# A change to a kernel

A Trainium2 kernel in raw Bass. Each change is traced through the code before it is run; then its result is given, and at the end why.

## The inputs

From the reference program:

~~~python
kernel_name = 'mk_recurrent_d2_jaxref_r8_80c78b'
~~~

The reference program's inputs, by name, type and shape:

~~~text
L0_attn_x: float32 [1, 1024, 256]
L0_attn_Wq: float32 [256, 256]
L0_attn_bq: float32 [256]
L0_attn_Wk: float32 [256, 256]
L0_attn_bk: float32 [256]
L0_attn_Wv: float32 [256, 256]
L0_attn_bv: float32 [256]
L0_attn_Wo: float32 [256, 256]
L0_attn_bo: float32 [256]
L0_ffn_wq_gate: int32 [704, 256]
L0_ffn_s_gate: float32 [704]
L0_ffn_wq_up: int32 [704, 256]
L0_ffn_s_up: float32 [704]
L0_ffn_wq_down: int32 [256, 704]
L0_ffn_s_down: float32 [256]
L1_attn_Wq: float32 [256, 2048]
L1_attn_Wk: float32 [256, 512]
L1_attn_Wv: float32 [256, 512]
L1_attn_Wo: float32 [2048, 256]
L1_ffn_Wr: float32 [8, 256]
L1_ffn_Wg: float32 [8, 176, 256]
L1_ffn_Wu: float32 [8, 176, 256]
L1_ffn_Wd: float32 [8, 256, 176]
L1_ffn_Wsg: float32 [352, 256]
L1_ffn_Wsu: float32 [352, 256]
L1_ffn_Wsd: float32 [256, 352]
~~~

## The kernel

This version passes the check below. Parts that the changes do not touch are left out, as marked.

~~~python
from contextlib import ExitStack
import numpy as np
import concourse.bass as bass
from concourse import mybir
F32, F32R = mybir.dt.float32, mybir.dt.float32r
F16, BF16, I32 = mybir.dt.float16, mybir.dt.bfloat16, mybir.dt.int32
ALU = mybir.AluOpType
ACT = mybir.ActivationFunctionType
AX = mybir.AxisListType
P = 128
T = 1024
D = 256
NT = T // P
NK = D // P
HALF = 512
NC = T // HALF
# ... lines 17 to 24 left out
KV1, GH1, DH1 = 4, 4, 128
# ... lines 26 to 31 left out
GWCOLS1 = NK * (GH1 * P + P + P)
def chunks_of(i):
    return (i * P + P + HALF - 1) // HALF
def chunks_before(units, tile_of):
    before = [0]
    for u in range(units):
        before.append(before[-1] + chunks_of(tile_of(u)))
# ... lines 39 to 51 left out
    def sem(self, name):
        return self.stack.enter_context(self.nc.semaphore(self.tag + name))
class Count:
    def __init__(self, sem, per):
        self.sem, self.per = sem, per
    def prime(self, eng):
        eng.sem_inc(self.sem, self.per)
    def at(self, g, n):
        return g * self.per + (self.per + n)
def f32(ap):
    return ap.bitcast(F32)
# ... lines 63 to 70 left out
def layer_norm(nc, tag, x_tok, xn_hi, xn_lo, ident, loads, side_jobs=None):
    with Scope(nc, tag) as s:
# ... lines 73 to 82 left out
        sd_done, norm_done = s.sem("ln_sd_done"), s.sem("ln_norm_done")
        xT_ready, hi_done, lo_done = s.sem("ln_xT_ready"), s.sem("ln_hi_done"), s.sem("ln_lo_done")
        with nc.Block() as block:
# ... lines 86 to 95 left out
            def _(dve):
# ... lines 97 to 108 left out
                dve.tensor_tensor(y[:, 1, :], y[:, 0, :], y[:, 0, :], ALU.mult).then_inc(small_done, 1)
                dve.wait_ge(small_done, 3)
                dve.tensor_tensor(y[:, 2, :], y[:, 1, :], ve[:, :], ALU.mult).then_inc(small_done, 1)
                dve.wait_ge(small_done, 4)
                dve.tensor_scalar(y[:, 1, :], y[:, 2, :], -0.5, 1.5, ALU.mult, ALU.add)\
                   .then_inc(small_done, 1)
                dve.wait_ge(small_done, 5)
                dve.tensor_tensor(rstd[:, :], y[:, 0, :], y[:, 1, :], ALU.mult).then_inc(small_done, 1)
                dve.wait_ge(small_done, 6)
                for t in range(NT):
                    dve.tensor_scalar(xn[:, t, :], x_tok[:, t, :], mv[:, t, 0:1], rstd[:, t:t + 1],
                                      ALU.subtract, ALU.mult).then_inc(norm_done, 1)
# ... lines 121 to 129 left out
            def _(pe):
                if loads:
                    pe.wait_ge(loaded, 16 * len(loads))
                for t in range(NT):
                    pe.wait_ge(norm_done, t + 1)
# ... lines 135 to 147 left out
def project0(nc, xn_hi, xn_lo, w_hi, w_lo, bias, rope_c, rope_s, ident, qT, kT, v3):
    QK = 2 * H0 * DH0
    with Scope(nc) as s:
# ... lines 151 to 164 left out
        with nc.Block() as block:
# ... lines 166 to 190 left out
            def _(dve):
                for t in range(NT):
# ... lines 193 to 204 left out
                    def table(tab, lo):
                        v = tab[:, t, :, lo::2] if lo is not None else tab[:, t, :, :]
                        n = DH0 // 2 if lo is not None else DH0
                        return v.unsqueeze(2).broadcast_to([P, 2, H0, n])
                    dve.tensor_tensor(y1, x, table(rope_c, None), ALU.mult).then_inc(rope_step, 1)
                    dve.tensor_tensor(y2[:, :, :, 0::2], x[:, :, :, 1::2], table(rope_s, 0),
                                      ALU.mult).then_inc(rope_step, 1)
                    dve.tensor_tensor(y2[:, :, :, 1::2], x[:, :, :, 0::2], table(rope_s, 1),
                                      ALU.mult).then_inc(rope_step, 1)
                    dve.wait_ge(rope_step, 4 * t + 3)
                    dve.tensor_tensor(rot[:, t % 2, :], t1[:, :], t2[:, :], ALU.add).then_inc(rope_step, 1)
                    for a, z in enumerate((zq, zk)):
                        r = rot[:, t % 2, a * D:a * D + D].rearrange("p (h d) -> p h d", h=H0)\
                            .unsqueeze(2).broadcast_to([P, H0, 2, DH0])
# ... lines 219 to 239 left out
            def _(act):
                for t in range(NT + 1):
                    if t < NT:
# ... lines 243 to 245 left out
                        for a, z in enumerate((zq, zk)):
                            r = rot[:, t % 2, a * D:a * D + D].rearrange("p (h d) -> p h d", h=H0)\
                                .unsqueeze(2).broadcast_to([P, H0, 2, DH0])
# ... lines 249 to 257 left out
def attention0(nc, qT, kT, v3, ident, ident_bf, mask, att):
    PER = 2 * NT * GH0
    tile_of = lambda u: u // GH0 % NT
    before = chunks_before(PER, tile_of)
    CH = before[-1]
    RING = 3
    with Scope(nc) as s:
# ... lines 265 to 267 left out
        prob = s.sb("a0_prob", [P, RING, T], F32)
# ... lines 269 to 272 left out
        rinv = s.sb("a0_rinv", [P, 2, GH0], F32)
# ... lines 274 to 277 left out
        zeroed = s.sem("a0_zeroed")
        staged = [s.sem(f"a0_staged{b}") for b in range(2)]
        scores_ready, max_done, exp_done = s.sem("a0_scores_ready"), s.sem("a0_max_done"), s.sem("a0_exp_done")
        pT_ready, hi_done, lo_done = s.sem("a0_pT_ready"), s.sem("a0_hi_done"), s.sem("a0_lo_done")
        o_ready, o_taken, rinv_done, out_done = (s.sem("a0_o_ready"), s.sem("a0_o_taken"),
                                                 s.sem("a0_rinv_done"), s.sem("a0_out_done"))
        NSTAGE = 2 * (GH0 // 2) + 1 + 1
        with nc.Block() as block:
            @block.sync
            def _(sp):
                sp.wait_ge(zeroed, 4)
# ... lines 289 to 306 left out
            def _(pool):
                for b in range(2):
                    for e in range(2):
                        rows = slice(64 - 64 * e, 128 - 64 * e)
                        pool.memset(f32(qs[b][rows, e::2, :]), 0.0).then_inc(zeroed, 1)
            @block.tensor
            def _(pe):
                with pe.Fori(0, 2, 1) as g:
                    for step in range(PER + 5):
                        if step < PER:
                            u = step
                            i, h, b = tile_of(u), u % GH0, u // (PER // 2)
# ... lines 319 to 321 left out
                            if u >= 2:
                                pe.wait_ge(exp_done, g * PER + (u - 1))
# ... lines 324 to 330 left out
                        if 3 <= step < PER + 3:
                            u = step - 3
                            i = tile_of(u)
                            pe.wait_ge(exp_done, g * PER + (u + 1))
                            for c in range(chunks_of(i)):
# ... lines 336 to 339 left out
                                for j in js:
                                    last = pe.transpose(X[m % 2][:, (j % 4) * P:(j % 4) * P + P],
                                                        prob[:, u % RING, j * P:j * P + P], ident[:, :])
                                last.then_inc(pT_ready, 1)
                        if step >= 5:
                            u = step - 5
                            i, h, b = tile_of(u), u % GH0, u // (PER // 2)
# ... lines 347 to 360 left out
            def _(act):
                with act.Fori(0, 2, 1) as g:
                    for step in range(PER + 3):
                        if 1 <= step < PER + 1:
                            u = step - 1
                            i = tile_of(u)
# ... lines 367 to 370 left out
                            act.activation(prob[:, u % RING, 0:n], S[u % 2][:, 0:n], ACT.Exp,
                                           bias=neg_max[:, u % 8:u % 8 + 1],
                                           accum_out=sums[:, u // GH0 % 4, u % GH0:u % GH0 + 1])\
                               .then_inc(exp_done, 1)
                        if step >= 3:
                            u = step - 3
                            i = tile_of(u)
# ... lines 378 to 387 left out
            def _(dve):
                with dve.Fori(0, 2, 1) as g:
                    for step in range(PER + 9):
                        if step < PER:
                            u = step
                            n = (tile_of(u) + 1) * P
# ... lines 394 to 396 left out
                        if 3 <= step < PER + 3:
                            u = step - 3
                            i = tile_of(u)
# ... lines 400 to 408 left out
                        if step >= 9 and step % GH0 == 1:
# ... lines 410 to 413 left out
                            dve.reciprocal(rinv[:, r % 2, :], sums[:, r % 4, :]).then_inc(rinv_done, 1)
# ... lines 415 to 418 left out
                            dve.wait_ge(rinv_done, g * done + (r + 1))
                            dve.wait_ge(o_taken, g * done + (r + 1))
                            dve.tensor_tensor(
# ... lines 422 to 424 left out
                                rinv[:, r % 2, :].unsqueeze(2).broadcast_to([P, GH0, DH0]),
                                ALU.mult).then_inc(out_done, 1)
def project_out0(nc, att, wo_hi, wo_lo, bo, ident, sT):
    with Scope(nc) as s:
# ... lines 429 to 431 left out
        acc = [s.ps(f"o0_acc{c}", [P, 2 * HALF]) for c in range(NC)]
        aT_ready, hi_done, lo_done, y_ready, y_done = (
            s.sem("o0_aT_ready"), s.sem("o0_hi_done"), s.sem("o0_lo_done"), s.sem("o0_y_ready"), s.sem("o0_y_done"))
        with nc.Block() as block:
            @block.tensor
            def _(pe):
# ... lines 438 to 443 left out
                for c in range(NC):
                    pe.wait_ge(lo_done, NK * (c + 1))
                    sl = slice(c * HALF, c * HALF + HALF)
                    for m in range(NK):
                        three_pass(pe, acc[c][:, m * HALF:m * HALF + HALF],
                                   [(wo_hi[:, k, m * P:m * P + P], wo_lo[:, k, m * P:m * P + P],
# ... lines 450 to 461 left out
            def _(dve):
# ... lines 463 to 471 left out
                for c in range(NC):
                    for m in range(NK):
                        n += 1
                        dve.wait_ge(y_ready, n)
                        dve.tensor_scalar(sT[:, m, c * HALF:c * HALF + HALF],
                                          acc[c][:, m * HALF:m * HALF + HALF],
                                          bo[:, m:m + 1], None, ALU.add).then_inc(y_done, 1)
def gated_ffn(nc, tag, tiles, weights, cols, offset, scales, down_scale, xn_hi, xn_lo, gate_hi, gT,
              side_loads=None, side_jobs=None):
    routed = gate_hi is not None
    with Scope(nc) as s:
# ... lines 483 to 495 left out
        acc = [s.ps(f"{tag}_acc{c}", [P, HALF]) for c in range(NK * NC)]
# ... lines 497 to 504 left out
        zeroed, opened, all_down, g_done = (s.sem(f"{tag}_zeroed"), s.sem(f"{tag}_opened"),
                                            s.sem(f"{tag}_all_down"), s.sem(f"{tag}_g_done"))
        NL = 2 if scales is not None else 1
        passes = tiles // 2
        half = lambda c: slice(c * HALF, c * HALF + HALF)
        def w(t, part, k):
            at = (part * NK + k) * P
            return t[:, at:at + P]
        def down(pe, b, stop):
            for c in range(NC):
                for m in range(NK):
                    cut = slice(m * P, m * P + P)
                    last = three_pass(pe, acc[m * NC + c][:, :],
# ... lines 518 to 520 left out
        with nc.Block() as block:
            @block.sync
            def _(sp):
                sp.dma_start(raw[0][:, :], weights[0, :, :]).then_inc(loaded[0], 16)
                if scales is not None:
# ... lines 526 to 528 left out
                with sp.Fori(0, passes, 1) as g:
                    for b in range(2):
                        n = 1 - b
                        sp.wait_ge(wd_lo_done[n].sem, wd_lo_done[n].at(g, b))
                        sp.dma_start(raw[n][:, :], weights[g * 2 + (b + 1), :, :]).then_inc(loaded[n], 16)
                        if scales is not None:
                            sp.wait_ge(h_done[n].sem, h_done[n].at(g, NC * b))
                            sp.dma_start(sc[n][:, :], scales[g * 2 + (b + 1), :, :]).then_inc(loaded[n], 16)
            @block.gpsimd
            def _(pool):
                for t in (h_hi, h_lo, wd_hi, wd_lo):
                    pool.memset(f32(t[1][:, :]), 0.0).then_inc(zeroed, 1)
# ... lines 541 to 543 left out
            def _(pe):
                pe.wait_ge(zeroed, 4)
                for b in range(2):
                    down_done[b].prime(pe)
                for a in acc:
# ... lines 549 to 551 left out
                with pe.Fori(0, passes, 1) as g:
                    for b in range(2):
# ... lines 554 to 559 left out
                        for c in range(NC):
                            pe.wait_ge(h_done[1 - b].sem, h_done[1 - b].at(g, c + 1 if b else 0))
# ... lines 562 to 570 left out
                        pe.wait_ge(wd_lo_done[1 - b].sem, wd_lo_done[1 - b].at(g, b))
                        pe.wait_ge(h_lo_done[1 - b].sem, h_lo_done[1 - b].at(g, NC * b))
                        down(pe, 1 - b, False).then_inc(down_done[1 - b].sem, 1)
                pe.wait_ge(wd_lo_done[1].sem, wd_lo_done[1].at(passes - 1, 1))
                pe.wait_ge(h_lo_done[1].sem, h_lo_done[1].at(passes - 1, NC))
                down(pe, 1, True).then_inc(all_down, 1)
            @block.scalar
            def _(act):
# ... lines 579 to 583 left out
                with act.Fori(0, passes, 1) as g:
                    for b in range(2):
                        for c in range(NC):
                            act.wait_ge(gate_ready[b], g * NC + (c + 1))
                            act.wait_ge(h_done[1 - b].sem, h_done[1 - b].at(g, c + 1 if b else 0))
                            act.activation(sg[:, c, :], G[c][:, :], ACT.Silu,
                                           **({"scale": sc[b][:, 0:1]} if scales is not None else {}))\
                               .then_inc(silu_done[b], 1)
                            if c == 0:
                                act.wait_ge(down_done[b].sem, down_done[b].at(g, b))
# ... lines 594 to 598 left out
                        for c in range(NC):
                            act.wait_ge(h_done[b].sem, h_done[b].at(g, c + 1))
# ... lines 601 to 603 left out
                for m in range(NK):
                    for c in range(NC):
                        act.activation(gT[:, m, half(c)], acc[m * NC + c][:, :], ACT.Silu,
                                       **({"scale": down_scale[:, m:m + 1]} if down_scale is not None else {}))\
                           .then_inc(g_done, 1)
            @block.vector
            def _(dve):
# ... lines 611 to 618 left out
                with dve.Fori(0, passes, 1) as g:
                    for b in range(2):
                        for c in range(NC):
# ... lines 622 to 629 left out
                            dve.wait_ge(h_hi_done[1 - b].sem, h_hi_done[1 - b].at(g, c + 1 if b else 0))
                            dve.wait_ge(h_lo_done[1 - b].sem, h_lo_done[1 - b].at(g, c + 1 if b else 0))
                            if routed:
                                dve.tensor_tensor(h1[:, c, :], U[c][:, :], sg[:, c, :], ALU.mult)\
# ... lines 634 to 636 left out
                                dve.tensor_tensor(hh[:, c, :], G[c][:, :], h1[:, c, :], ALU.mult)\
                                   .then_inc(h_done[b].sem, 1)
                            else:
                                dve.scalar_tensor_tensor(hh[:, c, :], U[c][:, :], sc[b][:, 1:2], sg[:, c, :],
                                                         ALU.mult, ALU.mult).then_inc(h_done[b].sem, 1)
                        for c in range(NC):
                            dve.wait_ge(h_hi_done[b].sem, h_hi_done[b].at(g, c + 1))
                            dve.tensor_tensor(h_lo[b][:, half(c)], hh[:, c, :], f32(h_hi[b][:, half(c)]),
                                              ALU.subtract).then_inc(h_lo_done[b].sem, 1)
def combine0(nc, xT, sT, gT, ident, x_tok):
    with Scope(nc) as s:
# ... lines 648 to 651 left out
        with nc.Block() as block:
            @block.vector
            def _(dve):
                for c in range(NC):
                    sl = slice(c * HALF, c * HALF + HALF)
                    dve.tensor_tensor(prod[:, :, sl], sT[:, :, sl], gT[:, :, sl], ALU.mult)\
# ... lines 658 to 678 left out
def route1(nc, xn_hi, xn_lo, wr, earlier, ident, gate_hi):
    E = 16
    with Scope(nc) as s:
# ... lines 682 to 692 left out
        wr_hi_done, step, act_step = s.sem("r1_wr_hi_done"), s.sem("r1_step"), s.sem("r1_act_step")
        logits_ready, lt_ready, wt_ready = s.sem("r1_logits_ready"), s.sem("r1_lt_ready"), s.sem("r1_wt_ready")
        zeroed, g_hi_done = s.sem("r1_zeroed"), s.sem("r1_g_hi_done")
        with nc.Block() as block:
            @block.gpsimd
            def _(pool):
                pool.memset(f32(gate_hi[:, :]), 0.0).then_inc(zeroed, 1)
                pool.memset(wt[:, :, E1:E1 + 1], 1.0).then_inc(zeroed, 1)
                pool.memset(wt[:, :, E1 + 1:E], 0.0).then_inc(zeroed, 1)
            @block.scalar
            def _(act):
# ... lines 704 to 710 left out
                act.wait_ge(zeroed, 3)
# ... lines 712 to 716 left out
            def _(pe):
# ... lines 718 to 729 left out
                pe.wait_ge(zeroed, 3)
# ... lines 731 to 735 left out
            def _(dve):
# ... lines 737 to 743 left out
                wide = lambda v: v.unsqueeze(2).broadcast_to([P, NT, E1])
# ... lines 745 to 751 left out
                dve.reciprocal(rank[:, 0, 0:NT], sm[:, :]).then_inc(step, 1)
                done(5)
                dve.tensor_tensor(e[:, 2, :, :], e[:, 1, :, :], wide(rank[:, 0, 0:NT]), ALU.mult)\
                   .then_inc(step, 1)
                done(6)
                this = e[:, 2, :, :].unsqueeze(3).broadcast_to([P, NT, E1, E1])
                other = e[:, 2, :, :].unsqueeze(2).broadcast_to([P, NT, E1, E1])
                c4 = lambda n: cmp[:, n, :, :].rearrange("p t (a b) -> p t a b", a=E1)
                dve.tensor_tensor(c4(0), other, this, ALU.is_gt).then_inc(step, 1)
                dve.tensor_tensor(c4(1), other, this, ALU.is_equal).then_inc(step, 1)
                done(8)
                dve.tensor_tensor(cmp[:, 2, :, :], cmp[:, 1, :, :],
                                  earlier[:, :].unsqueeze(1).broadcast_to([P, NT, E1 * E1]), ALU.mult)\
                   .then_inc(step, 1)
                done(9)
                dve.tensor_tensor(cmp[:, 1, :, :], cmp[:, 0, :, :], cmp[:, 2, :, :], ALU.add)\
                   .then_inc(step, 1)
                done(10)
                dve.tensor_reduce(rank[:, 0, :].rearrange("p (t e) -> p t e", t=NT), c4(1), AX.X, ALU.add)\
                   .then_inc(step, 1)
                done(11)
                dve.tensor_scalar(rank[:, 1, :], rank[:, 0, :], float(TOPK) - 0.5, None, ALU.is_lt)\
                   .then_inc(step, 1)
                done(12)
                dve.tensor_tensor(wt[:, :, 0:E1], e[:, 2, :, :],
                                  rank[:, 1, :].rearrange("p (t e) -> p t e", t=NT), ALU.mult)\
                   .then_inc(step, 1)
                for c in range(NC):
                    sl = slice(c * HALF, c * HALF + HALF)
                    dve.wait_ge(g_hi_done, c + 1)
                    dve.tensor_tensor(gate_hi[32:32 + E, sl], WT[c][0:E, :], f32(gate_hi[0:E, sl]),
                                      ALU.subtract).then_inc(step, 1)
def attention1(nc, xn_hi, xn_lo, raw, w_hi, w_lo, w_qkv, w_out, rope_c, rope_s, ident, ident_bf, mask, acc):
    PER = NT * GH1
    PAIRS = PER // 2
    tile_of = lambda u: u // GH1
    FIRST = NT // NC * GH1
    NH = GH1 + 2
    NP = NH * NC
    RH = GH1 + 1
    QC = RH * NC
    head_of = lambda n: (GH1, *range(GH1), GH1 + 1)[n % NH]
    bank_of = lambda n: n % 4 if n < NH else 3 - 2 * (n % 2)
    chunk_at = lambda u: chunks_before(PER, tile_of)[u] + (1 if u < FIRST else NC)
    CH = chunk_at(PER)
    V_CHUNK = (0, chunk_at(FIRST) - 1)
    chunk_in_step = lambda step: NH + step // 2 if step % 2 == 0 and 0 <= step < 2 * NH else None
    RP, RX = 3, 2
    with Scope(nc) as s:
        zero = s.sb("a1_zero", [P, 1], F32)
        wo_hi = s.sb("a1_wo_hi", [P, GH1, D], F32R)
        wo_lo = s.sb("a1_wo_lo", [P, GH1, D], F32R)
        q_hi = s.sb("a1_q_hi", [P, GH1 + 1, T], F32R)
        q_lo = s.sb("a1_q_lo", [P, GH1 + 1, T], F32R)
        vT = s.sb("a1_vT", [P, T], F32)
        v_hi = s.sb("a1_v_hi", [P, T], F32R)
        v_lo = s.sb("a1_v_lo", [P, T], F32R)
        swapped = s.sb("a1_swapped", [P, 2, HALF], F32)
        t1 = s.sb("a1_t1", [P, 2, HALF], F32)
        t2 = s.sb("a1_t2", [P, 2, HALF], F32)
        rot = s.sb("a1_rot", [P, 2, HALF], F32)
        prob = s.sb("a1_prob", [P, RP, T], F32)
        p_hi = s.sb("a1_p_hi", [P, RX, NT, 2, P], F32R)
        p_lo = s.sb("a1_p_lo", [P, RX, NT, 2, P], F32R)
        o_hi = s.sb("a1_o_hi", [P, GH1, HALF], F32R)
        o_lo = s.sb("a1_o_lo", [P, GH1, HALF], F32R)
        neg_max = s.sb("a1_neg_max", [P, 8], F32)
        sums = s.sb("a1_sums", [P, 8], F32)
        rinv = s.sb("a1_rinv", [P, 8], F32)
        S = [s.ps(f"a1_S{b}", [P, 2 * HALF]) for b in range(2)]
        X = [s.ps(f"a1_X{b}", [P, HALF]) for b in range(2)]
        O = [s.ps(f"a1_O{b}", [P, HALF]) for b in range(2)]
        proj = [S[n // 2][:, (n % 2) * HALF:(n % 2) * HALF + HALF] for n in range(4)]
        loaded, w_step = s.sem("a1_loaded"), Count(s.sem("a1_w_step"), 4)
        proj_ready, swap_done, terms_done, rot_done = (Count(s.sem("a1_proj_ready"), NP), s.sem("a1_swap_done"),
                                                       s.sem("a1_terms_done"), s.sem("a1_rot_done"))
        q_hi_done, q_lo_done = s.sem("a1_q_hi_done"), s.sem("a1_q_lo_done")
        vT_done = s.sem("a1_vT_done")
        scores_ready, max_done, exp_done = s.sem("a1_scores_ready"), s.sem("a1_max_done"), s.sem("a1_exp_done")
        rinv_done, norm_done = s.sem("a1_rinv_done"), s.sem("a1_norm_done")
# ... lines 832 to 838 stand in the diff
                with sp.Fori(0, KV1, 1) as g:
                    sp.wait_ge(w_step.sem, w_step.at(g, 0))
                    sp.dma_start(raw[:, 0:GH1 * D], w_out[g, :, :]).then_inc(loaded, 16)
                    sp.wait_ge(w_step.sem, w_step.at(g, 2))
# ... lines 843 to 853 stand in the diff
                    pool.tensor_tensor(hi, raw[:, 0:n], zero[:, :].broadcast_to([P, n]), ALU.add)\
                        .then_inc(w_step.sem, 1)
# ... lines 856 to 867 stand in the diff
                    pool.wait_ge(loaded, g * 32 + 32)
                    pool.wait_ge(proj_ready.sem, proj_ready.at(g, NP))
                    split(flat(w_hi[:, :, :]), flat(w_lo[:, :, :]), GWCOLS1, 2)
            @block.tensor
            def _(pe):
                proj_ready.prime(pe)
                y_ready.prime(pe)
                def project(n):
                    m, sl = head_of(n), slice(n // NH * HALF, n // NH * HALF + HALF)
                    three_pass(pe, proj[bank_of(n)],
                               [(w_hi[:, k, m * P:m * P + P], w_lo[:, k, m * P:m * P + P],
                                 xn_hi[:, k, sl], xn_lo[:, k, sl]) for k in range(NK)])\
                        .then_inc(proj_ready.sem, 1)
                def transpose_v(c):
                    pe.wait_ge(vT_done, g * NC + (c + 1))
                    if c:
                        pe.wait_ge(lo_done, g * CH + (V_CHUNK[c] - 1))
                    for j in range(4):
                        t = 4 * c + j
                        last = pe.transpose(X[V_CHUNK[c] % 2][:, j * P:j * P + P], vT[:, t * P:t * P + P],
                                            ident[:, :])
                    last.then_inc(x_ready, 1)
                def project_out(m):
                    three_pass(pe, O[m][:, :],
# ... lines 892 to 906 stand in the diff
                    for step in range(PER + 6):
                        if step < PER:
                            u = step
                            i, h = tile_of(u), u % GH1
                            n, rows = (i + 1) * P, slice(i * P, i * P + P)
                            if u >= 2:
                                pe.wait_ge(exp_done, g * PER + (u - 1))
                            if u == FIRST:
                                pe.wait_ge(q_lo_done, g * QC + QC)
                                pe.wait_ge(vT_done, g * NC + NC)
                            for a in range(0, n, HALF):
                                e = min(a + HALF, n)
                                three_pass(pe, S[u % 2][:, a:e],
                                           [(q_hi[:, h, rows], q_lo[:, h, rows],
                                             q_hi[:, GH1, a:e], q_lo[:, GH1, a:e])], stop=e != n)
                            pe.matmul(S[u % 2][:, n - P:n], ident_bf[:, :], mask[:, :], start=False,
                                      stop=True).then_inc(scores_ready, 1)
                        if step == 0:
# ... lines 925 to 930 stand in the diff
                            pe.wait_ge(norm_done, g * PER + (u + 1))
                            for c in range(chunks_of(i)):
                                m = chunk_at(u) + c
                                if m >= 2:
                                    pe.wait_ge(lo_done, g * CH + (m - 1))
                                for j in range(4 * c, min(4 * c + 4, i + 1)):
                                    last = pe.transpose(X[m % 2][:, (j % 4) * P:(j % 4) * P + P],
                                                        prob[:, u % RP, j * P:j * P + P], ident[:, :])
                                last.then_inc(x_ready, 1)
                        if step == FIRST + 5:
                            pe.wait_ge(o_lo_done.sem, o_lo_done.at(g, PAIRS // 2))
                            pe.wait_ge(w_step.sem, w_step.at(g, 2))
                            for m in range(NK):
                                project_out(m)
                        if 5 <= step < PER + 5 and step % 2 == 1:
                            p = (step - 5) // 2
                            i = tile_of(2 * p)
                            pe.wait_ge(lo_done, g * CH + chunk_at(2 * p + 1) + chunks_of(i))
                            if p % 8 >= 2:
                                pe.wait_ge(o_lo_done.sem, o_lo_done.at(g, p - 1))
                            else:
                                pe.wait_ge(y_done.sem, y_done.at(g, p % 8 + 1 + (NK if p >= 8 else 0)))
                            three_pass(pe, O[p % 2][:, 0:2 * P],
                                       [(v_hi[:, j * P:j * P + P], v_lo[:, j * P:j * P + P],
                                         p_hi[:, p % RX, j].rearrange("p h c -> p (h c)"),
                                         p_lo[:, p % RX, j].rearrange("p h c -> p (h c)"))
                                        for j in range(i + 1)]).then_inc(o_ready, 1)
                        n = chunk_in_step(step)
                        if n is not None:
                            if n == NH + 1:
                                pe.wait_ge(vT_done, g * NC + 1)
                            if n >= NH + 2:
# ... lines 963 to 968 stand in the diff
            @block.scalar
            def _(act):
                def exchange(n):
                    act.wait_ge(proj_ready.sem, proj_ready.at(g, n + 1))
                    c, r = n // NH, n - n // NH
                    if head_of(n) > GH1:
                        act.activation(vT[:, c * HALF:c * HALF + HALF], proj[bank_of(n)], ACT.Copy)\
                           .then_inc(vT_done, 1)
                        return
                    if r >= 2:
                        act.wait_ge(terms_done, g * 2 * QC + 2 * (r - 2) + 2)
                    for e in range(2):
                        act.activation(swapped[64 * e:64 * e + 64, r % 2, :],
                                       proj[bank_of(n)][64 - 64 * e:128 - 64 * e, :], ACT.Copy)\
                           .then_inc(swap_done, 1)
                def q_high(n):
                    m, c, r = head_of(n), n // NH, n - n // NH
                    if m > GH1:
                        return
                    act.wait_ge(rot_done, g * QC + (r + 1))
                    act.activation(q_hi[:, m, c * HALF:c * HALF + HALF], rot[:, r % 2, :],
                                   ACT.Copy, scale=SCALE1 if m < GH1 else 1.0).then_inc(q_hi_done, 1)
                def v_high(c):
                    act.wait_ge(x_ready, g * CH + (V_CHUNK[c] + 1))
                    act.activation(v_hi[:, c * HALF:c * HALF + HALF], X[V_CHUNK[c] % 2][:, :], ACT.Copy)\
                       .then_inc(hi_done, 1)
                with act.Fori(0, KV1, 1) as g:
                    for n in range(NH + 1):
                        if n < NH:
                            exchange(n)
                        if n >= 1:
                            q_high(n - 1)
                    for step in range(PER + 5):
                        if step == 1:
                            v_high(0)
                        if step == FIRST + 3:
                            v_high(1)
                        if 1 <= step < PER + 1:
                            u = step - 1
                            n = (tile_of(u) + 1) * P
                            act.wait_ge(max_done, g * PER + (u + 1))
                            if u >= RP:
                                act.wait_ge(x_ready, g * CH + chunk_at(u - RP) + chunks_of(tile_of(u - RP)))
                            act.activation(prob[:, u % RP, 0:n], S[u % 2][:, 0:n], ACT.Exp,
                                           bias=neg_max[:, u % 8:u % 8 + 1],
                                           accum_out=sums[:, u % 8:u % 8 + 1]).then_inc(exp_done, 1)
                        if 3 <= step < PER + 3:
                            u = step - 3
                            i, p = tile_of(u), u // 2
                            if p >= RX:
                                act.wait_ge(o_ready, g * PAIRS + (p - RX + 1))
                            for c in range(chunks_of(i)):
                                m = chunk_at(u) + c
                                js = slice(4 * c, min(4 * c + 4, i + 1))
                                act.wait_ge(x_ready, g * CH + (m + 1))
                                act.activation(p_hi[:, p % RX, js, u % 2, :],
# ... lines 1025 to 1031 stand in the diff
                            act.activation(prob[:, u % RP, 0:n], prob[:, u % RP, 0:n], ACT.Copy,
                                           scale=rinv[:, u % 8:u % 8 + 1]).then_inc(norm_done, 1)
                        if step >= 6 and step % 2 == 0:
                            p = (step - 6) // 2
                            i, h = tile_of(2 * p), 2 * p % GH1
                            act.wait_ge(o_ready, g * PAIRS + (p + 1))
                            if p % 8 == 0:
                                act.wait_ge(y_ready.sem, y_ready.at(g, NC * NK if p else NK))
                            act.activation(o_hi[:, h:h + 2, (i % 4) * P:(i % 4) * P + P],
                                           O[p % 2][:, 0:2 * P].rearrange("p (h c) -> p h c", h=2),
                                           ACT.Copy).then_inc(o_hi_done, 1)
                        if chunk_in_step(step - 1) is not None:
                            exchange(chunk_in_step(step - 1))
                        if chunk_in_step(step - 3) is not None:
# ... lines 1046 to 1052 stand in the diff
                    m, c, r = head_of(n), n // NH, n - n // NH
                    if m > GH1:
                        return
                    sl, b = slice(c * HALF, c * HALF + HALF), r % 2
                    dve.wait_ge(swap_done, g * 2 * QC + 2 * r + 2)
                    if r >= 2:
                        dve.wait_ge(rot_done, g * QC + (r - 1))
                    dve.tensor_tensor(t1[:, b, :], proj[bank_of(n)], rope_c[:, sl], ALU.mult)\
                       .then_inc(terms_done, 1)
                    dve.tensor_tensor(t2[:, b, :], swapped[:, b, :], rope_s[:, sl], ALU.mult)\
                       .then_inc(terms_done, 1)
                def add_y(g, c, m):
                    n = (NK if c == 0 else 0) + m
                    at = acc[:, m, c * HALF:c * HALF + HALF]
                    dve.wait_ge(y_ready.sem, y_ready.at(g, n + 1))
                    dve.wait_ge(y_done.sem, y_done.at(g, n))
                    dve.tensor_tensor(at, O[m][:, :], at, ALU.add).then_inc(y_done.sem, 1)
                def q_low(n):
                    m, c, r = head_of(n), n // NH, n - n // NH
                    if m > GH1:
                        return
                    sl = slice(c * HALF, c * HALF + HALF)
                    dve.wait_ge(q_hi_done, g * QC + (r + 1))
                    dve.scalar_tensor_tensor(q_lo[:, m, sl], rot[:, r % 2, :],
                                             SCALE1 if m < GH1 else 1.0, f32(q_hi[:, m, sl]),
                                             ALU.mult, ALU.subtract).then_inc(q_lo_done, 1)
                def v_low(c):
                    sl = slice(c * HALF, c * HALF + HALF)
                    dve.wait_ge(hi_done, g * CH + (V_CHUNK[c] + 1))
                    dve.tensor_tensor(v_lo[:, sl], X[V_CHUNK[c] % 2][:, :], f32(v_hi[:, sl]), ALU.subtract)\
                       .then_inc(lo_done, 1)
                with dve.Fori(0, KV1, 1) as g:
                    for n in range(NH + 1):
                        if n < NH:
                            rope_terms(n)
                        if n >= 1:
                            q_low(n - 1)
                    for m in range(NK):
                        add_y(g, 1, m)
                    for step in range(PER + 6):
                        if 2 <= step < PER + 2:
                            u = step - 2
                            dve.wait_ge(exp_done, g * PER + (u + 1))
                            dve.reciprocal(rinv[:, u % 8:u % 8 + 1], sums[:, u % 8:u % 8 + 1])\
                               .then_inc(rinv_done, 1)
                        if step < PER:
                            u = step
                            n = (tile_of(u) + 1) * P
                            dve.wait_ge(scores_ready, g * PER + (u + 1))
                            dve.tensor_reduce(neg_max[:, u % 8:u % 8 + 1], S[u % 2][:, 0:n], AX.X,
                                              ALU.max, negate=True).then_inc(max_done, 1)
                        if step == 1:
                            v_low(0)
                        if step == FIRST + 3:
                            v_low(1)
                        if 3 <= step < PER + 3:
                            u = step - 3
                            i, p = tile_of(u), u // 2
                            for c in range(chunks_of(i)):
                                m = chunk_at(u) + c
                                js = slice(4 * c, min(4 * c + 4, i + 1))
                                dve.wait_ge(hi_done, g * CH + (m + 1))
                                dve.tensor_tensor(p_lo[:, p % RX, js, u % 2, :],
                                                  X[m % 2][:, 0:(js.stop - js.start) * P]
                                                  .rearrange("p (a c) -> p a c", c=P),
                                                  f32(p_hi[:, p % RX, js, u % 2, :]),
                                                  ALU.subtract).then_inc(lo_done, 1)
                        if 6 <= step < PER + 5 and step % 2 == 0:
                            p = (step - 6) // 2
                            i, h = tile_of(2 * p), 2 * p % GH1
                            sl = slice((i % 4) * P, (i % 4) * P + P)
                            dve.wait_ge(o_hi_done, g * PAIRS + (p + 1))
                            dve.tensor_tensor(o_lo[:, h:h + 2, sl],
                                              O[p % 2][:, 0:2 * P].rearrange("p (h c) -> p h c", h=2),
                                              f32(o_hi[:, h:h + 2, sl]), ALU.subtract)\
                               .then_inc(o_lo_done.sem, 1)
                        if chunk_in_step(step - 1) is not None:
                            rope_terms(chunk_in_step(step - 1))
                        if chunk_in_step(step - 3) is not None:
                            q_low(chunk_in_step(step - 3))
                        if step == FIRST + 5:
# ... lines 1134 to 1137 left out
def combine1(nc, xT, sT, gT, out):
    with Scope(nc) as s:
# ... lines 1140 to 1142 left out
        with nc.Block() as block:
            @block.vector
            def _(dve):
                for k in range(NK):
                    dve.tensor_tensor(prod[:, k, :], sT[:, k, :], gT[:, k, :], ALU.mult)\
# ... lines 1148 to 1157 left out
def build(nc, a):
    with Scope(nc) as s:
# ... lines 1160 to 1170 left out
        wo_hi = s.sb("wo_hi", [P, NK, D], F32R)
        wo_lo = s.sb("wo_lo", [P, NK, D], F32R)
        split = s.sem("w0_split")
        with Scope(nc) as s0:
# ... lines 1175 to 1177 left out
            with Scope(nc) as s1:
# ... lines 1179 to 1194 left out
                def split_weights(pool, loaded):
# ... lines 1196 to 1199 left out
                    for src, hi, lo in ((w0, w0_hi, w0_lo), (wo, wo_hi, wo_lo)):
# ... lines 1201 to 1210 left out
            project_out0(nc, att, wo_hi, wo_lo, bo, ident, sT)
# ... lines 1212 to 1217 left out
        with Scope(nc) as s1:
            raw = s1.sb("wqkv_raw", [P, GWCOLS1], F32)
            w_hi = s1.sb("wqkv_hi", [P, NK, (GH1 + 2) * P], F32R)
            w_lo = s1.sb("wqkv_lo", [P, NK, (GH1 + 2) * P], F32R)
# ... lines 1222 to 1243 left out
def _constants():
# ... lines 1245 to 1261 left out
    c["earlier"] = np.broadcast_to((b < e).astype(f).reshape(1, -1), (P, E1 * E1)).copy()
# ... lines 1263 to 1279 left out
def kernel(**inputs):
# ... lines 1281 to 1301 left out
    q = x["L1_attn_Wq"].reshape(NK, P, KV1, GH1 * DH1)
# ... lines 1303 to 1306 left out
    arrays["wo1"] = np.ascontiguousarray(
        x["L1_attn_Wo"].reshape(KV1, GH1, P, D).transpose(0, 2, 1, 3).reshape(KV1, P, GH1 * D))
# ... lines 1309 to 1316 left out
~~~

## The check

Each version is built for the chip and then run in the instruction-level simulator with its race detector on. The run must end, and the outputs must be finite and agree with the reference within bounds. A version can fail by a data race, a semaphore race, a deadlock, NaN or inf, wrong values, a read of memory that it has not written, or a refusal by the build. The simulator fills memory that was never written with NaN and refuses most reads of bytes that still belong to an earlier tile.

## Change 1, to the kernel above

~~~diff
--- before.py
+++ after.py
@@ -832,7 +832,7 @@
         x_ready, hi_done, lo_done = s.sem("a1_x_ready"), s.sem("a1_hi_done"), s.sem("a1_lo_done")
         o_ready, o_hi_done, o_lo_done = s.sem("a1_o_ready"), s.sem("a1_o_hi_done"), Count(s.sem("a1_o_lo_done"), PAIRS)
         y_ready, y_done = Count(s.sem("a1_y_ready"), NC * NK), Count(s.sem("a1_y_done"), NC * NK)
-        zeroed = s.sem("a1_zeroed")
+        zeroed, zero_done = s.sem("a1_zeroed"), s.sem("a1_zero_done")
         with nc.Block() as block:
             @block.sync
             def _(sp):
@@ -843,11 +843,8 @@
                     sp.dma_start(raw[:, :], w_qkv[g + 1, :, :]).then_inc(loaded, 16)
             @block.gpsimd
             def _(pool):
-                pool.memset(acc[:, :, :], 0.0).then_inc(zeroed, 1)
-                pool.memset(zero[:, :], 0.0).then_inc(zeroed, 1)
-                for t in (o_hi, o_lo, wo_hi, wo_lo):
-                    pool.memset(f32(t[:, :, :]), 0.0).then_inc(zeroed, 1)
-                pool.wait_ge(zeroed, 6)
+                pool.memset(zero[:, :], 0.0).then_inc(zero_done, 1)
+                pool.wait_ge(zero_done, 1)
                 w_step.prime(pool)
                 flat = lambda v: v.rearrange("p a b -> p (a b)")
                 def split(hi, lo, n, done):
@@ -856,12 +853,25 @@
                     pool.wait_ge(w_step.sem, w_step.at(g, done + 1))
                     pool.tensor_tensor(lo, raw[:, 0:n], f32(hi), ALU.subtract).then_inc(w_step.sem, 1)
                 with pool.Fori(0, KV1, 1) as g:
-                    for r in range(QC):
+                    def rope_sum(r):
                         pool.wait_ge(terms_done, g * 2 * QC + 2 * r + 2)
                         if r >= 2:
                             pool.wait_ge(q_lo_done, g * QC + (r - 1))
                         pool.tensor_tensor(rot[:, r % 2, :], t1[:, r % 2, :], t2[:, r % 2, :], ALU.add)\
                             .then_inc(rot_done, 1)
+                    def divide(u):
+                        n = (tile_of(u) + 1) * P
+                        pool.wait_ge(rinv_done, g * PER + (u + 1))
+                        pool.tensor_tensor(prob[:, u % RP, 0:n], prob[:, u % RP, 0:n],
+                                           rinv[:, u % 8:u % 8 + 1].broadcast_to([P, n]), ALU.mult)\
+                            .then_inc(norm_done, 1)
+                    for r in range(RH):
+                        rope_sum(r)
+                    for step in range(2, FIRST + 2):
+                        n = chunk_in_step(step - 1)
+                        if n is not None and head_of(n) <= GH1:
+                            rope_sum(n - n // NH)
+                        divide(step - 2)
                     pool.wait_ge(loaded, g * 32 + 16)
                     pool.wait_ge(y_ready.sem, y_ready.at(g, NK))
                     split(flat(wo_hi[:, :, :]), flat(wo_lo[:, :, :]), GH1 * D, 0)
@@ -892,15 +902,14 @@
                                [(wo_hi[:, h, m * P:m * P + P], wo_lo[:, h, m * P:m * P + P],
                                  o_hi[:, h, :], o_lo[:, h, :]) for h in range(GH1)])\
                         .then_inc(y_ready.sem, 1)
-                pe.wait_ge(zeroed, 6)
+                for n in range(4):
+                    project(n)
+                pe.wait_ge(zeroed, 5)
                 with pe.Fori(0, KV1, 1) as g:
-                    pe.wait_ge(w_step.sem, w_step.at(g, 0))
-                    for n in range(NH):
-                        if n >= 4:
-                            pe.wait_ge(terms_done, g * 2 * QC + 2 * (n - 4) + 1)
-                        if n == 4:
-                            pe.wait_ge(o_lo_done.sem, o_lo_done.at(g, 0))
-                            project_out(0)
+                    pe.wait_ge(o_lo_done.sem, o_lo_done.at(g, 0))
+                    project_out(0)
+                    for n in range(4, NH):
+                        pe.wait_ge(terms_done, g * 2 * QC + 2 * (n - 4) + 1)
                         project(n)
                     project_out(1)
                     pe.wait_ge(q_lo_done, g * QC + RH)
@@ -925,6 +934,11 @@
                             transpose_v(0)
                         if step == FIRST + 3:
                             transpose_v(1)
+                        if step == PER + 2:
+                            pe.wait_ge(w_step.sem, w_step.at(g, 4))
+                            pe.wait_ge(exp_done, g * PER + PER)
+                            project(0)
+                            project(1)
                         if 3 <= step < PER + 3:
                             u = step - 3
                             i = tile_of(u)
@@ -963,6 +977,8 @@
                                 r = n - 2 - n // NH
                                 pe.wait_ge(terms_done, g * 2 * QC + 2 * r + 1)
                             project(n)
+                    for n in (2, 3):
+                        project(n)
                 pe.wait_ge(o_lo_done.sem, o_lo_done.at(KV1, 0))
                 for m in range(NK):
                     project_out(m)
@@ -1025,7 +1041,7 @@
                                                X[m % 2][:, 0:(js.stop - js.start) * P]
                                                .rearrange("p (a c) -> p a c", c=P),
                                                ACT.Copy).then_inc(hi_done, 1)
-                        if 2 <= step < PER + 2:
+                        if FIRST + 2 <= step < PER + 2:
                             u = step - 2
                             n = (tile_of(u) + 1) * P
                             act.wait_ge(rinv_done, g * PER + (u + 1))
@@ -1046,7 +1062,9 @@
                             q_high(chunk_in_step(step - 3))
             @block.vector
             def _(dve):
-                dve.wait_ge(zeroed, 6)
+                for t in (acc, o_hi, o_lo, wo_hi, wo_lo):
+                    dve.memset(t[:, :, :] if t is acc else f32(t[:, :, :]), 0.0).then_inc(zeroed, 1)
+                dve.wait_ge(zeroed, 5)
                 y_done.prime(dve)
                 o_lo_done.prime(dve)
                 def rope_terms(n):
~~~

### Trace

1. The diff, in order.
   - Semaphores: `zero_done` is added.
   - Pool preamble: only `zero` is memset, then a wait on `zero_done` >= 1. The memsets of `acc`, `o_hi`, `o_lo`, `wo_hi`, `wo_lo` leave Pool.
   - Pool loop: `for r in range(QC)` becomes `rope_sum(r)` for `range(RH)`, then steps 2 to FIRST+1 mixing `rope_sum` and the new `divide` (touches `prob`, `rinv`, `norm_done`, `rot`, `rot_done`).
   - PE: projections 0 to 3 move ahead of the loop, the `w_step` wait at the loop head goes, and `project_out(0)` comes before n = 4.
   - PE step PER+2: waits on `w_step` and `exp_done`, then `project(0)` and `project(1)`; 2 and 3 follow after the steps (S[0], S[1]).
   - ACT: normalisation runs only for steps FIRST+2 and up.
   - DVE: five memsets on `zeroed`, and a wait for 5.

2. Constants: GH1 = 4, NT = 8, NC = 2, so PER = 32, FIRST = 16, NH = 6, NP = 12, RH = 5, QC = 10. `head_of` cycles (4, 0, 1, 2, 3, 5). `chunk_in_step(s)` gives 6, 7, 8, 9, 10, 11 for s = 0, 2, 4, 6, 8, 10.

3. Memsets. Is anything used before DVE clears it? PE reads `wo_hi`, `wo_lo`, `o_hi`, `o_lo` in `project_out(0)`, after `pe.wait_ge(zeroed, 5)`. Pool's split overwrites `wo_hi` after `y_ready.at(0, NK)`, which needs both output projections of PE, hence `zeroed`. ACT's first `o_hi` write waits on `y_ready` too. `acc` is touched only by DVE in this block, as far as printed. `zero` is read by Pool itself behind `zero_done`. Five tensors give exactly 5.

4. Early projections. Who orders `w_hi` for g = 0? `w_step.at(0, 0)` is 4, which `w_step.prime(pool)` alone supplies, so the removed wait never stood for a group 0 split in this block. The first contents come from before it (lines 1222 to 1243, left out). For later groups, the wait `w_step.at(g, 4)` at step 34 equals `at(g+1, 0)`, so it replaces the removed one.

5. `proj_ready` counts. Prime gives 12, the prologue makes 16, n = 4 and 5 make 18, n = 6 to 11 make 24 = `at(0, 12)`. Pool's split of `w_hi` waits for 24. Then four more at the tail make 28 for the next group. The counts agree. Banks: `project(0..3)` at the tail cover S[0] and S[1]; `exp_done` >= g*32+32 means every exp has read S, and each exp waited on `max_done`. No bank conflict there.

6. Shared `norm_done`. Pool increments for u = 0 to 15, ACT from u = 16. Could ACT's increment at step 18 overtake Pool's for u = 15? In step 18 ACT first waits for `x_ready` of u = 15, and PE produces that only after `norm_done` reaches 16. The increments are ordered. The in-place `prob` access is safe as well: exp of u waits for `x_ready` of u-3, whose transposes followed the divide. `rinv` slots repeat after 8 units, covered by the same chain. GpSimd operands are all in SBUF, which is legal.

7. Does Pool still make all ten rope sums per group? The prologue `for r in range(RH)` gives r = 0, 1, 2, 3, 4, i.e. n = 0 to 4 (n = 5 is the v head). The loop is `for step in range(2, FIRST + 2)` with `n = chunk_in_step(step - 1)`:
   - step 2: `chunk_in_step(1)` is None; `divide(0)`.
   - step 3: n = 7, head 0, r = 7 - 1 = 6; `divide(1)`.
   - step 5: n = 8, r = 7.
   - step 7: n = 9, r = 8.
   - step 9: n = 10, r = 9.
   - step 11: n = 11, head 5, skipped.
   
   n = 6 belongs to step 1, since `chunk_in_step(0)` = 6, and the range begins at 2. `head_of(6)` is 4, so `head_of(n) <= GH1` holds and r = 5 is needed. No printed Pool line calls `rope_sum(5)`. Pool makes nine sums, not ten.

8. Consequence for the first group. After the prologue `rot_done` = 5. DVE at step 1 runs `rope_terms(6)` (r = 5), bringing `terms_done` to 12. ACT at step 3 performs `exchange(7)`, then `q_high(6)`, which waits `rot_done` >= 6. Does the run stop here? Pool's `rope_sum(6)` waits `terms_done` >= 14 and `q_lo_done` >= 5. DVE at step 3 calls `rope_terms(7)` before `q_low(6)`, with `rot_done` >= 5 met, so 14 is reached. Pool writes `rot[:, 0]` and makes `rot_done` 6. ACT passes and reads `rot[:, 1]`, which still holds r = 3. That corrupts the k head of the second half, finite and ordered, but the values are not compared until the end.

9. The middle trips shift by one. `rope_sum(7)` wants `terms_done` 16 and `q_lo_done` 6; both arrive, giving `rot_done` 7, and `q_high(7)` (r = 6) passes. `rope_sum(8)` gives 8 for `q_high(8)`, and `rope_sum(9)` gives 9 for `q_high(9)` (r = 8). Is there a race in this drift? `rope_sum(7)` overwrites `rot[:, 1]` only after `q_low(6)`, `rope_sum(8)` overwrites `rot[:, 0]` after `q_low(7)`. `rope_terms(9)` (r = 8) waits `rot_done` >= 7, so Pool has finished r = 7 and therefore its earlier r = 6 count; the `q_lo_done` and `terms_done` chain through DVE orders the rest. No unordered pair appears.

10. Last trip. At ACT step 11, `chunk_in_step(8)` = 10, head 3, r = 9: `act.wait_ge(rot_done, g * QC + (r + 1))` asks for 10 while g = 0. Pool has incremented nine times. DVE at step 11 waits in `q_low(10)` for `q_hi_done` >= 10, which ACT owes. Pool goes on to divides: DVE's step 11 reciprocal was for u = 9, so `divide(10)` waits for `rinv_done` >= 11, which DVE never posts. Pool's next `rope_sum(0)` lies in group 1, behind that divide. ACT waits on Pool, Pool on DVE, DVE on ACT: a closed cycle.

11. Weighing. The missing `rope_sum(5)` is certain on every schedule. Its stale k data comes first in time but raises nothing by itself; the run cannot reach the output comparison, because `rot_done` stays at 9 against a wait for 10 in the first group. The other moved pieces (memsets, early projections, divides) close. The forecast is a hang.

Verdict before the run: it deadlocks (chance of passing: 2 in 100).

### Result

The version deadlocked.

~~~text
DeadlockException: Deadlock detected!
simulate(): machine quiescent with 17 timeline(s) still parked — deadlock:
  Core 0: ACT waits for PL, PL waits for DVE, DVE waits for ACT.
  The program has branches, so an instruction said to be still to come may never run.
  Core 0: ACT is stuck at I-6734 (Activation, kernel.py:1005): a1_rot_done (Sem226) is 9 and must be >= 10. PL I-5214 (TensorTensor, kernel.py:860) adds 1 on each pass of its loop, and PL is stuck in that loop at I-5315; 8 more inst
~~~

## Trying a fix

Steps 7 and 10 found this fault: `rope_sum(5)`, due at step 1, is absent because `range(2, FIRST + 2)` skips it, so `a1_rot_done` (Sem226) stays at 9 while ACT must see 10. The repair supplies that tenth sum, before `divide(0)`.

~~~diff
--- before.py
+++ after.py
@@ -868,9 +868,10 @@
                     for r in range(RH):
                         rope_sum(r)
-                    for step in range(2, FIRST + 2):
+                    for step in range(1, FIRST + 2):
                         n = chunk_in_step(step - 1)
                         if n is not None and head_of(n) <= GH1:
                             rope_sum(n - n // NH)
-                        divide(step - 2)
+                        if step >= 2:
+                            divide(step - 2)
                     pool.wait_ge(loaded, g * 32 + 16)
                     pool.wait_ge(y_ready.sem, y_ready.at(g, NK))
~~~

Step 1 now gives n = 6 and r = 5, so Pool makes ten sums in order and the guard keeps sixteen divides. `rope_sum(5)` needs `terms_done` 12 from DVE step 1, before `divide(0)` needs DVE step 2. Later sums need only divides already made. The risk is a second fault behind the hang, in the early projections or the shared `norm_done`; the counts for both close, so a pass is likely. Chance of passing: 88 in 100.

The patched version passed the check.

The pass confirms that the restored `rope_sum(5)`, which brings the sums of a group back to ten, closes the hang; the patched version was not run on a chip. The patch cures the fault: the guard keeps the same sixteen divides, and the only waits added are those that `rope_sum(5)` itself makes. It gives up no part of the change, and the printed code shows no second place to mend. The early projections, the moved memsets and the shared `norm_done` passed together, so none is proven alone.

## Why change 1 failed

The rule comes from the code: in each group Pool must make the `QC` rope sums that the waits on `rot_done` assume. Before the change `for r in range(QC)` made all of them, and ACT did every division. A chip would hang too, by the same counts; the Trainium skill's page "Debugging Trainium Hangs" names unsatisfiable semaphore waits as a usual cause. Not run.

The trace in hindsight. The forecast was right, and by the real cause. Step 7 decided it by listing n for each step, and step 10 followed the count to the circle of three engines; both hold. The result settles the value of `rot_done` and that circle. It does not show the stale `rot[:, 1]` read of step 8, which the code implies and the patched version no longer has. Step 4 rested on left-out lines for the first contents of `w_hi`. The moved memsets, early projections and shared `norm_done` of steps 3 to 6 also stand in the patched version, which passed.

To carry over. When a loop on one engine is split into a prologue and an interleaved part keyed to a step offset such as `chunk_in_step(step - 1)`, list the indices it yields from its first step and compare their number with the count the waits of the other engines assume.
